# Start-up reordering of the attention and FFN kernel: input loads split and resequenced, PE kept busy through the first tile's attention

A Trainium2 kernel in raw Bass, reviewed for correctness before it was run.

## The reference

~~~python
import numpy as np
import jax
import jax.numpy as jnp
def _softmax(x, axis=-1):
    return jax.nn.softmax(x, axis=axis)
def _gelu(x):
    return jax.nn.gelu(x, approximate=True)
def _silu(x):
    return jax.nn.silu(x)
def _sigmoid(x):
    return jax.nn.sigmoid(x)
def _layernorm(x, axis=-1, eps=1e-05):
    m = jnp.mean(x, axis=axis, keepdims=True)
    v = jnp.var(x, axis=axis, keepdims=True)
    return (x - m) / jnp.sqrt(v + eps)
def _scatter_add(tgt, idx, src, axis=0):
    return tgt.at[idx].add(src)
def _segment_sum(src, seg, n):
    return jax.ops.segment_sum(src, seg, n)
kernel_name = 'mk_xattn_ffn_d1_seqx_r4_77f853'
def setup_inputs(seed: int=0):
    np.random.seed(seed)
    _w = jnp.asarray
    def _rec_inputs():
        import jax
        import jax.numpy as jnp
        _rk = jax.random.key(seed)
        x = 7.22e-05 + 1 * jax.random.normal(jax.random.fold_in(_rk, 1), (8, 256, 256), jnp.float32)
        _lenS = 256 - jax.random.randint(jax.random.fold_in(_rk, 7), (8,), 0, max(1, 256 // 4) + 1, jnp.int32)
        _lenS2 = 256 - jax.random.randint(jax.random.fold_in(_rk, 8), (8,), 0, max(1, 256 // 4) + 1, jnp.int32)
        _ctx_1024P = jax.random.normal(jax.random.fold_in(_rk, 11), (8, 16, 256), jnp.float32)
        _ctx_1024c = jax.random.dirichlet(jax.random.fold_in(_rk, 511), 0.3 * jnp.ones((16,), jnp.float32), (8, 256))
        _ctx_1024t = jnp.einsum('bsk,bkd->bsd', _ctx_1024c, _ctx_1024P)
        _ctx_1024t = _ctx_1024t * jax.lax.rsqrt(jnp.mean(jnp.square(_ctx_1024t)) + 1e-12) * 0.953939
        ctx_1024 = 4.13588e-05 + 0.999923 * (_ctx_1024t + 0.3 * jax.random.normal(jax.random.fold_in(_rk, 611), (8, 256, 256), jnp.float32))
        _validS = jnp.arange(256)[None, :] < _lenS[:, None]
        _validS2 = jnp.arange(256)[None, :] < _lenS2[:, None]
        _causal = jnp.tril(jnp.ones((256, 256), dtype=bool))
        mask_BxS2_ik1 = jnp.where(jnp.broadcast_to(_validS2[:, :], (8, 256)), 1, 0).astype(jnp.int32)
        return (x, ctx_1024, mask_BxS2_ik1)
    x, ctx_1024, mask_BxS2_ik1 = _rec_inputs()
    def _L0_xattn_setup():
        import jax, jax.numpy as jnp
        import numpy as np
        import math
        B, T, EMB = (4, 512, 256)
        PAD_TAIL = 64
        key = jax.random.key(seed)
        kq, kk, kv = jax.random.split(key, 3)
        query = jax.random.normal(kq, (B, T, EMB), dtype=jnp.float32)
        k = jax.random.normal(kk, (B, T, EMB), dtype=jnp.float32)
        value = jax.random.normal(kv, (B, T, EMB), dtype=jnp.float32)
        attention_mask = jnp.concatenate([jnp.ones((B, T - PAD_TAIL), dtype=jnp.int32), jnp.zeros((B, PAD_TAIL), dtype=jnp.int32)], axis=1)
        return {'query': query, 'key': k, 'value': value, 'attention_mask': attention_mask}
    _L0_xattn_all = _L0_xattn_setup()
    _L0_xattn_in = {k: v for k, v in _L0_xattn_all.items() if k in ()}
    del _L0_xattn_all
    def _L0_ffn_setup():
        import jax, jax.numpy as jnp
        import numpy as np
        D_IN, D_HID = (256, 1024)
        def _ternary(key, shape):
            return jax.random.randint(key, shape, -1, 2).astype(jnp.float32)
        def _tlin(x, w, s):
            return jnp.einsum('bsi,oi->bso', x, w) * s
        key = jax.random.key(seed)
        ks = jax.random.split(key, 12)
        inv = lambda fan: 1.0 / np.sqrt(fan).astype(np.float32)
        return {'x': jax.random.normal(ks[0], (4, 512, D_IN), dtype=jnp.float32), 'w1_w': _ternary(ks[1], (D_HID, D_IN)), 'w1_s': jax.random.uniform(ks[2], (D_HID,), dtype=jnp.float32) * inv(D_IN), 'w2_w': _ternary(ks[3], (D_HID, D_IN)), 'w2_s': jax.random.uniform(ks[4], (D_HID,), dtype=jnp.float32) * inv(D_IN), 'h1_w': _ternary(ks[5], (D_HID, D_HID)), 'h1_s': jax.random.uniform(ks[6], (D_HID,), dtype=jnp.float32) * inv(D_HID), 'h2_w': _ternary(ks[7], (D_HID, D_HID)), 'h2_s': jax.random.uniform(ks[8], (D_HID,), dtype=jnp.float32) * inv(D_HID), 'w3_w': _ternary(ks[9], (D_IN, D_HID)), 'w3_s': jax.random.uniform(ks[10], (D_IN,), dtype=jnp.float32) * inv(D_HID)}
    _L0_ffn_all = _L0_ffn_setup()
    _L0_ffn_in = {k: v for k, v in _L0_ffn_all.items() if k in ('w1_w', 'w1_s', 'w2_w', 'w2_s', 'h1_w', 'h1_s', 'h2_w', 'h2_s', 'w3_w', 'w3_s')}
    del _L0_ffn_all
    return {'x': x, 'ctx_1024': ctx_1024, 'mask_BxS2_ik1': mask_BxS2_ik1, 'L0_ffn_w1_w': _L0_ffn_in['w1_w'], 'L0_ffn_w1_s': _L0_ffn_in['w1_s'], 'L0_ffn_w2_w': _L0_ffn_in['w2_w'], 'L0_ffn_w2_s': _L0_ffn_in['w2_s'], 'L0_ffn_h1_w': _L0_ffn_in['h1_w'], 'L0_ffn_h1_s': _L0_ffn_in['h1_s'], 'L0_ffn_h2_w': _L0_ffn_in['h2_w'], 'L0_ffn_h2_s': _L0_ffn_in['h2_s'], 'L0_ffn_w3_w': _L0_ffn_in['w3_w'], 'L0_ffn_w3_s': _L0_ffn_in['w3_s']}
def reference(x, ctx_1024, mask_BxS2_ik1, L0_ffn_w1_w, L0_ffn_w1_s, L0_ffn_w2_w, L0_ffn_w2_s, L0_ffn_h1_w, L0_ffn_h1_s, L0_ffn_h2_w, L0_ffn_h2_s, L0_ffn_w3_w, L0_ffn_w3_s):
    import jax
    import jax.numpy as jnp
    def _L0_xattn_ref(query, key, value, attention_mask):
        import jax, jax.numpy as jnp
        import numpy as np
        import math
        B, T, EMB = (4, 512, 256)
        PAD_TAIL = 64
        Bq, Tq, emb = query.shape
        Tk = key.shape[1]
        scale = 1.0 / math.sqrt(emb)
        scores = jnp.einsum('bqd,bkd->bqk', query, key) * scale
        neg_inf = jnp.float32(-jnp.inf)
        if Tq == Tk:
            causal = jnp.triu(jnp.ones((Tq, Tk), dtype=bool), k=1)
            scores = jnp.where(causal[None, :, :], neg_inf, scores)
        key_pad = (attention_mask == 0)[:, None, :]
        scores = jnp.where(key_pad, neg_inf, scores)
        attn = jax.nn.softmax(scores, axis=-1)
        out = jnp.einsum('bqk,bkd->bqd', attn, value)
        return out
    def _L0_ffn_ref(x, w1_w, w1_s, w2_w, w2_s, h1_w, h1_s, h2_w, h2_s, w3_w, w3_s):
        import jax, jax.numpy as jnp
        import numpy as np
        D_IN, D_HID = (256, 1024)
        def _ternary(key, shape):
            return jax.random.randint(key, shape, -1, 2).astype(jnp.float32)
        def _tlin(x, w, s):
            return jnp.einsum('bsi,oi->bso', x, w) * s
        h = jax.nn.silu(_tlin(x, w1_w, w1_s)) * _tlin(x, w2_w, w2_s)
        h = jax.nn.gelu(_tlin(h, h1_w, h1_s), approximate=False)
        h = jax.nn.gelu(_tlin(h, h2_w, h2_s), approximate=False)
        return _tlin(h, w3_w, w3_s)
    x = x + _L0_xattn_ref(_layernorm(x, axis=-1), ctx_1024, ctx_1024, mask_BxS2_ik1)
    x = x + _L0_ffn_ref(_layernorm(x, axis=-1), L0_ffn_w1_w, L0_ffn_w1_s, L0_ffn_w2_w, L0_ffn_w2_s, L0_ffn_h1_w, L0_ffn_h1_s, L0_ffn_h2_w, L0_ffn_h2_s, L0_ffn_w3_w, L0_ffn_w3_s)
    return x
_drawn_inputs = setup_inputs
def setup_inputs(seed=0):
    import zlib
    import numpy as np
    out = dict(_drawn_inputs(seed))
    spreads = {}
    factors = {}
    for name, (base, spread) in spreads.items():
        noise = np.random.default_rng([zlib.crc32(name.encode()), seed]).standard_normal(out[name].shape)
        drawn = base * np.exp(spread * noise) if base else spread * noise
        out[name] = jnp.asarray(drawn.astype(out[name].dtype))
    for name, factor in factors.items():
        out[name] = (out[name] * factor).astype(out[name].dtype)
    return out
~~~

## The kernel before

This version passed the check below.

~~~python
from contextlib import ExitStack
import concourse.bass as bass
from concourse import mybir
F32 = mybir.dt.float32
F32R = mybir.dt.float32r
BF16 = mybir.dt.bfloat16
I32 = mybir.dt.int32
U16 = mybir.dt.uint16
ALU = mybir.AluOpType
ACT = mybir.ActivationFunctionType
RADD = bass.bass_isa.ReduceOp.add
P = 128
BATCH, SEQ, EMB, HID = 8, 256, 256, 1024
PAIR = 2
TOK = PAIR * SEQ
TILES = BATCH // PAIR
ROWS = TOK // P
EC = EMB // P
HC = HID // P
KEYS = P + SEQ
EPS = 1e-5
SCALE = float(EMB) ** -0.5
MASKED = -1.5e38
FLOOR = -1.0e37
PIECE = 1024
GU_P = 2 * EC * HID // PIECE
H_P = HC * HID // PIECE
DOWN_P = HC * EMB // PIECE
PIECES = GU_P + 2 * H_P + DOWN_P
GATE_UP_A, GATE_UP_B, HID1A, HID1B, HID2A, HID2B, HID2C, DOWN = range(8)
HID1_CHUNKS = {HID1A: (0, 4), HID1B: (4, 8)}
HID2_CHUNKS = {HID2A: (0, 3), HID2B: (3, 5), HID2C: (5, 8)}
SPANS = {GATE_UP_A: (0, GU_P // 2), GATE_UP_B: (GU_P // 2, GU_P), DOWN: (PIECES - DOWN_P, PIECES)}
SPANS.update({seg: (GU_P + a, GU_P + b) for seg, (a, b) in HID1_CHUNKS.items()})
SPANS.update({seg: (GU_P + H_P + a, GU_P + H_P + b) for seg, (a, b) in HID2_CHUNKS.items()})
RING = 6
CH = 3 * HC
def xattn_ffn(nc, x, ctx_rows_d, ctx_cols_d, mask_d, weights_d, scales_d, down_scale_d, out):
    staged_d = nc.dram_tensor("weights_staged", [PIECES, P, PIECE], F32).ap()
    x_v = x.rearrange("(t r p) d -> t p r d", p=P, r=ROWS)
    ctx_v = ctx_rows_d.rearrange("(t r p) d -> t p r d", p=P, r=ROWS)
    out_v = out.rearrange("(t r p) d -> t p r d", p=P, r=ROWS)
    stack = ExitStack()
    with stack:
        def sb(name, shape, dt=F32):
            return stack.enter_context(nc.sbuf_tensor(name, shape, dt))
        def sem(name):
            return stack.enter_context(nc.semaphore(name))
        weights = sb("weights", [P, PIECES, PIECE], F32R)
        h_hi = [sb(f"h_hi{n}", [P, HC, TOK], F32R) for n in range(2)]
        h_lo = [sb(f"h_lo{n}", [P, HC, TOK], F32R) for n in range(2)]
        xn_hi = sb("xn_hi", [P, EC, TOK], F32R)
        xn_lo = sb("xn_lo", [P, EC, TOK], F32R)
        x_in = sb("x_in", [P, ROWS, EMB])
        x_attn = sb("x_attn", [P, ROWS, EMB])
        residual = sb("residual", [P, ROWS, EMB])
        ctx_rows = sb("ctx_rows", [P, ROWS, EMB])
        ctx_cols = sb("ctx_cols", [P, EC, TOK])
        mask = sb("mask", [P, PAIR, KEYS])
        work = sb("work", [P, ROWS * EMB])
        turned = sb("turned", [P, EC * TOK])
        gate = sb("gate", [P, 2, TOK])
        act32 = sb("act32", [P, 3, TOK])
        down_scale = sb("down_scale", [P, EMB])
        scales = sb("scales", [P, 4, HC])
        ident = sb("ident", [P, P])
        tri = sb("tri", [P, P])
        scaled = sb("scaled", [P, 2, EMB])
        low_sums = sb("low_sums", [P, PIECES])
        seg_flags = sb("seg_flags", [P, len(SPANS)])
        stats = sb("stats", [P, ROWS, 6])
        mean_var = sb("mean_var", [P, ROWS, 2])
        var_eps = sb("var_eps", [P, ROWS])
        rstd = sb("rstd", [P, ROWS])
        minus_half = sb("minus_half", [P, ROWS])
        row_max = sb("row_max", [P, ROWS])
        neg_max = sb("neg_max", [P, ROWS])
        row_sum = sb("row_sum", [P, ROWS])
        warm_in = sb("warm_in", [P, 1])
        warm = sb("warm", [P, 2])
        inv_sum = sb("inv_sum", [P, ROWS])
        xn = work[:].rearrange("p (r d) -> p r d", r=ROWS)
        probs = work[:, 0:PAIR * KEYS].rearrange("p (b k) -> p b k", b=PAIR)
        q_cols = turned[:].rearrange("p (b c t) -> p b c t", b=PAIR, c=EC)
        test_out = scaled[:].rearrange("p n d -> p (n d)").bitcast(BF16)
        probs_t = turned[:, 0:PAIR * KEYS].rearrange("p (b k) -> p b k", b=PAIR)
        gate_scale, up_scale, h1_scale, h2_scale = (scales[:, n] for n in range(4))
        att = [stack.enter_context(nc.psum_tensor(f"att{n}", [P, 512], F32)) for n in range(2)]
        ring = [stack.enter_context(nc.psum_tensor(f"ring{n}", [P, 512], F32)) for n in range(RING)]
        staged = [sem(f"staged{n}") for n in range(PIECES)]
        loaded = [sem(f"loaded{n}") for n in range(PIECES)]
        consts_in = sem("consts_in")
        x_loaded = sem("x_loaded")
        ctx_loaded = sem("ctx_loaded")
        mask_loaded = sem("mask_loaded")
        out_stored = sem("out_stored")
        ident_made = sem("ident_made")
        tri_made = sem("tri_made")
        pool_step = sem("pool_step")
        rstd_ready = sem("rstd_ready")
        flag_ready = sem("flag_ready")
        low_summed = sem("low_summed")
        q_evacuated = sem("q_evacuated")
        probs_ready = sem("probs_ready")
        xn_hi_ready = sem("xn_hi_ready")
        residual_set = sem("residual_set")
        gate_done = sem("gate_done")
        hi_done = sem("hi_done")
        gelu_done = sem("gelu_done")
        stats_step = sem("stats_step")
        moments = sem("moments")
        xn_ready = sem("xn_ready")
        maxed = sem("maxed")
        mask_step = sem("mask_step")
        mask_made = sem("mask_made")
        neg_ready = sem("neg_ready")
        inv_ready = sem("inv_ready")
        probs_evac = sem("probs_evac")
        x_attn_done = sem("x_attn_done")
        xn_split = sem("xn_split")
        gated = sem("gated")
        hi_made = sem("hi_made")
        split = sem("split")
        down_free = sem("down_free")
        result_done = sem("result_done")
        q_turned = sem("q_turned")
        scores_done = sem("scores_done")
        probs_turned = sem("probs_turned")
        attended = sem("attended")
        xn_turned = sem("xn_turned")
        gate_mm = sem("gate_mm")
        up_mm = sem("up_mm")
        hid_mm = sem("hid_mm")
        down_mm = sem("down_mm")
        def half(b, q):
            return (b, slice(0, P)) if q == 0 else (b, slice(P, KEYS))
        block = stack.enter_context(nc.Block())
        @block.sync
        def _(sp):
            def load_context(t):
                sp.dma_start(ctx_cols[:], ctx_cols_d[t]).then_inc(ctx_loaded, 16)
                sp.dma_start(ctx_rows[:], ctx_v[t]).then_inc(ctx_loaded, 16)
            def load_mask(t):
                sp.dma_start(mask[:].bitcast(I32), mask_d[t].partition_broadcast(P)).then_inc(mask_loaded, 16)
            def load_next(t):
                sp.wait_ge(x_attn_done, ROWS * t)
                sp.dma_start(x_in[:], x_v[t]).then_inc(x_loaded, 16)
                load_context(t)
                sp.wait_ge(maxed, ROWS * t)
                load_mask(t)
            def stage(n):
                sp.dma_start(staged_d[n], weights_d[n]).then_inc(staged[n], 16)
            def load_piece(n):
                sp.wait_ge(staged[n], 16)
                sp.dma_start(weights[:, n].bitcast(F32), staged_d[n]).then_inc(loaded[n], 16)
            def store(t):
                for r in range(ROWS):
                    sp.wait_ge(result_done, ROWS * t + r + 1)
                    sp.dma_start(out_v[t][:, r], residual[:, r]).then_inc(out_stored, 16)
            ahead = 4
            sp.dma_start(x_in[:], x_v[0]).then_inc(x_loaded, 16)
            load_mask(0)
            sp.dma_start(ctx_cols[:], ctx_cols_d[0]).then_inc(ctx_loaded, 16)
            stage(0)
            stage(1)
            sp.dma_start(ctx_rows[:], ctx_v[0]).then_inc(ctx_loaded, 16)
            sp.dma_start(scales[:], scales_d).then_inc(consts_in, 16)
            sp.dma_start(down_scale[:], down_scale_d.partition_broadcast(P)).then_inc(consts_in, 16)
            stage(2)
            stage(3)
            for n in range(PIECES):
                load_piece(n)
                if n + ahead < PIECES:
                    stage(n + ahead)
                if n == SPANS[HID1A][1] - 1:
                    load_next(1)
            with sp.Fori(0, TILES - 2) as t:
                load_next(t + 2)
                store(t)
            for t in range(TILES - 2, TILES):
                store(t)
            sp.wait_ge(out_stored, 16 * ROWS * TILES)
        @block.gpsimd
        def _(pool):
            steps = [0]
            def chain(ins):
                ins.then_inc(pool_step, 1)
                steps[0] += 1
                pool.wait_ge(pool_step, steps[0])
            chain(nc.gpsimd.memset(ident[:], 0.0))
            nc.gpsimd.affine_select(out=ident[:], in_=ident[:], compare_op=ALU.not_equal, fill=1.0, base=0,
                                    pattern=[[-1, P]], channel_multiplier=1).then_inc(ident_made, 1)
            nc.gpsimd.memset(minus_half[:], -0.5).then_inc(ident_made, 1)
            chain(nc.gpsimd.memset(tri[:], 0.0))
            nc.gpsimd.affine_select(out=tri[:], in_=tri[:], compare_op=ALU.is_ge, fill=MASKED, base=0,
                                    pattern=[[-1, P]], channel_multiplier=1).then_inc(tri_made, 1)
            pool.wait_ge(ident_made, 2)
            def make_rstd(t, norm, rows=range(ROWS)):
                pool.wait_ge(moments, ROWS * (2 * t + norm) + rows[-1] + 1)
                cols = slice(rows[0], rows[-1] + 1)
                chain(nc.gpsimd.tensor_scalar(var_eps[:, cols], mean_var[:, cols, 1], 1.0, EPS, ALU.mult, ALU.add))
                nc.gpsimd.tensor_tensor(rstd[:, cols], var_eps[:, cols], minus_half[:, cols], op=ALU.pow
                                        ).then_inc(rstd_ready, len(rows))
            def combine_flag(seg):
                first, end = SPANS[seg]
                pool.wait_ge(low_summed, end)
                while end - first > 1:
                    h = (end - first) // 2
                    chain(nc.gpsimd.tensor_tensor(low_sums[:, first:first + h], low_sums[:, first:first + h],
                                                  low_sums[:, end - h:end], op=ALU.add))
                    end -= h
                nc.gpsimd.partition_all_reduce(seg_flags[:, seg:seg + 1], low_sums[:, first:first + 1], P, RADD
                                               ).then_inc(flag_ready, 1)
            for norm in range(2):
                for b in range(PAIR):
                    make_rstd(0, norm, range(2 * b, 2 * b + 2))
                if norm == 0:
                    combine_flag(GATE_UP_A)
            combine_flag(GATE_UP_B)
            combine_flag(HID1A)
            make_rstd(1, 0)
            for seg in (HID1B, HID2A, HID2B, HID2C):
                combine_flag(seg)
            make_rstd(1, 1)
            combine_flag(DOWN)
            for t in range(2, TILES):
                make_rstd(t, 0)
                make_rstd(t, 1)
        @block.scalar
        def _(act):
            def test_piece(n):
                act.wait_ge(loaded[n], 16)
                if n:
                    act.wait_ge(low_summed, n)
                low = weights[:, n].bitcast(U16)[:, 0:2 * PIECE:2]
                nc.scalar.activation(test_out, low, ACT.Copy, accum_out=low_sums[:, n:n + 1]
                                     ).then_inc(low_summed, 1)
            def evacuate_q(t):
                for b in range(PAIR):
                    act.wait_ge(q_turned, PAIR * t + b + 1)
                    nc.scalar.activation(turned[:, b * 512:(b + 1) * 512], att[b][:], ACT.Copy, scale=SCALE
                                         ).then_inc(q_evacuated, 1)
            def exponentials(t):
                for n in range(ROWS):
                    b, cols = half(n // 2, n % 2)
                    if n % 2 == 0:
                        act.wait_ge(neg_ready, PAIR * t + b + 1)
                    nc.scalar.activation(probs[:, b, cols], probs[:, b, cols], ACT.Exp, bias=neg_max[:, n:n + 1],
                                         accum_out=row_sum[:, n:n + 1]).then_inc(probs_ready, 1)
            def split_xn(t):
                for b in range(PAIR):
                    act.wait_ge(xn_turned, PAIR * t + b + 1)
                    nc.scalar.activation(xn_hi[:, :, b * SEQ:(b + 1) * SEQ],
                                         att[b][:].rearrange("p (c t) -> p c t", c=EC), ACT.Copy
                                         ).then_inc(xn_hi_ready, 1)
            def set_residual(t):
                act.wait_ge(x_attn_done, ROWS * (t + 1))
                if not isinstance(t, int) or t > 0:
                    act.wait_ge(out_stored, 16 * ROWS * t)
                nc.scalar.activation(residual[:], x_attn[:], ACT.Copy).then_inc(residual_set, 1)
            def hi_part(t, c):
                act.wait_ge(gated, HC * t + c + 1)
                nc.scalar.activation(h_hi[0][:, c], act32[:, c % 3], ACT.Copy).then_inc(hi_done, 1)
            def first_layer(t, tests=()):
                for c in range(HC + 1):
                    if c < HC:
                        act.wait_ge(gate_mm, HC * t + c + 1)
                        if c >= 2 or not isinstance(t, int) or t > 0:
                            act.wait_ge(gated, HC * t + c - 1)
                        nc.scalar.activation(gate[:, c % 2], ring[2 * c % RING][:], ACT.Silu,
                                             scale=gate_scale[:, c:c + 1]).then_inc(gate_done, 1)
                    if c >= 1:
                        hi_part(t, c - 1)
                    if c % 2 == 0 and tests:
                        test_piece(tests.pop(0))
            def gelu(t, layer, c):
                n = HC * (layer + 1) + c
                scale = (h1_scale, h2_scale)[layer]
                act.wait_ge(hid_mm, 2 * HC * t + HC * layer + c + 1)
                act.wait_ge(split, CH * t + n - 2)
                nc.scalar.activation(act32[:, n % 3], ring[(2 * HC + HC * layer + c) % RING][:], ACT.Gelu,
                                     scale=scale[:, c:c + 1]).then_inc(gelu_done, 1)
            def tile(t, tests=None, more=True):
                tests = tests or {}
                first_layer(t, tests.get("first layer", []))
                for layer in range(2):
                    for c in range(HC):
                        gelu(t, layer, c)
                        if (layer, c) == (0, 0):
                            set_residual(t)
                        for n in tests.get((layer, c), []):
                            test_piece(n)
                        if more and (layer, c) == (0, HID1_CHUNKS[HID1A][1] - 1):
                            evacuate_q(t + 1)
                        if more and (layer, c) == (0, HC - 1):
                            exponentials(t + 1)
                if more:
                    split_xn(t + 1)
                    nc.scalar.activation(warm[:, 1:2], warm_in[:], ACT.Silu)
            act.wait_ge(down_free, ROWS)
            nc.scalar.activation(warm[:, 0:1], warm_in[:], ACT.Exp)
            evacuate_q(0)
            exponentials(0)
            for n in range(*SPANS[GATE_UP_A]):
                test_piece(n)
            split_xn(0)
            for n in range(*SPANS[GATE_UP_B]):
                test_piece(n)
            act.wait_ge(consts_in, 32)
            tests = {"first layer": list(range(*SPANS[HID1A]))}
            n = SPANS[HID1A][1]
            for at in ((0, 0), (0, 1), (0, 2), (0, 2), (0, 4), (0, 5), (0, 6), (1, 0), (1, 1), (1, 2), (1, 3), (1, 3),
                       (1, 5), (1, 6)):
                tests.setdefault(at, []).append(n)
                n += 1
            tile(0, tests)
            with act.Fori(1, TILES - 1) as t:
                tile(t)
            tile(TILES - 1, more=False)
        @block.vector
        def _(dve):
            def norm_stats(r, src):
                nc.vector.bn_stats(out=stats[:, r], in_=src[:, r]).then_inc(stats_step, 1)
            def wait_stats(t, norm, r):
                dve.wait_ge(stats_step, ROWS * (2 * t + norm) + r + 1)
            def norm_moments(r):
                nc.vector.bn_aggr(out=mean_var[:, r], in_=stats[:, r]).then_inc(moments, 1)
            def normalise(t, norm, src, r):
                if r % 2 == 0:
                    dve.wait_ge(moments, ROWS * (2 * t + norm) + r + 2)
                    dve.wait_ge(rstd_ready, ROWS * (2 * t + norm) + (r + 2 if isinstance(t, int) and t == 0 else ROWS))
                nc.vector.tensor_scalar(xn[:, r], src[:, r], mean_var[:, r, 0:1], rstd[:, r:r + 1],
                                        ALU.subtract, ALU.mult).then_inc(xn_ready, 1)
            def make_mask(t):
                dve.wait_ge(mask_loaded, 16 * (t + 1))
                nc.vector.tensor_scalar(mask[:], mask[:].bitcast(I32), 0.0, MASKED, ALU.is_equal, ALU.mult
                                        ).then_inc(mask_step, 1)
                dve.wait_ge(mask_step, t + 1)
                for b in range(PAIR):
                    for at in (0, KEYS - P):
                        ins = nc.vector.tensor_tensor(mask[:, b, at:at + P], mask[:, b, at:at + P], tri[:],
                                                      op=ALU.add)
                ins.then_inc(mask_made, 1)
            def wait_scores(t):
                dve.wait_ge(mask_made, t + 1)
                dve.wait_ge(scores_done, PAIR * (t + 1))
            def mask_and_max(t, b):
                for n in (2 * b, 2 * b + 1):
                    _, cols = half(b, n % 2)
                    nc.vector.tensor_tensor_reduce(out=probs[:, b, cols], in0=att[b][:, cols], in1=mask[:, b, cols],
                                                   scale=1.0, scalar=FLOOR, op0=ALU.add, op1=ALU.max,
                                                   accum_out=row_max[:, n:n + 1]).then_inc(maxed, 1)
                dve.wait_ge(maxed, ROWS * t + 2 * b + 2)
                nc.vector.tensor_scalar(neg_max[:, 2 * b:2 * b + 2], row_max[:, 2 * b:2 * b + 2], -1.0, None, ALU.mult
                                        ).then_inc(neg_ready, 1)
            def evacuate_probs(t):
                for b in range(PAIR):
                    dve.wait_ge(probs_turned, PAIR * t + b + 1)
                    nc.vector.tensor_copy(probs_t[:, b], att[b][:, 0:KEYS]).then_inc(probs_evac, 1)
            def add_attention(t, b):
                dve.wait_ge(probs_ready, ROWS * t + 2 * b + 2)
                nc.vector.reciprocal(inv_sum[:, 2 * b:2 * b + 2], row_sum[:, 2 * b:2 * b + 2]).then_inc(inv_ready, 1)
                dve.wait_ge(inv_ready, PAIR * t + b + 1)
                if b == 0 and (not isinstance(t, int) or t > 0):
                    dve.wait_ge(residual_set, t)
                dve.wait_ge(attended, PAIR * t + b + 1)
                for r in (2 * b, 2 * b + 1):
                    nc.vector.scalar_tensor_tensor(out=x_attn[:, r], in0=att[b][:, (r % 2) * EMB:][:, 0:EMB],
                                                   scalar=inv_sum[:, r:r + 1], in1=x_in[:, r],
                                                   op0=ALU.mult, op1=ALU.add).then_inc(x_attn_done, 1)
                dve.wait_ge(x_attn_done, ROWS * t + 2 * b + 2)
                for r in (2 * b, 2 * b + 1):
                    norm_stats(r, x_attn)
            def split_xn(t):
                for b in range(PAIR):
                    toks = slice(b * SEQ, (b + 1) * SEQ)
                    dve.wait_ge(xn_hi_ready, PAIR * t + b + 1)
                    nc.vector.tensor_tensor(xn_lo[:, :, toks], att[b][:].rearrange("p (c t) -> p c t", c=EC),
                                            xn_hi[:, :, toks].bitcast(F32), op=ALU.subtract).then_inc(xn_split, 1)
            def lo_part(t, n, buf, c):
                nc.vector.tensor_tensor(h_lo[buf][:, c], act32[:, n % 3], h_hi[buf][:, c].bitcast(F32),
                                        op=ALU.subtract).then_inc(split, 1)
            def first_layer(t):
                for c in range(HC + 1):
                    if c < HC:
                        dve.wait_ge(up_mm, HC * t + c + 1)
                        dve.wait_ge(gate_done, HC * t + c + 1)
                        if not isinstance(t, int) or CH * t + c - 2 > 0:
                            dve.wait_ge(split, CH * t + c - 2)
                        nc.vector.scalar_tensor_tensor(out=act32[:, c % 3], in0=ring[(2 * c + 1) % RING][:],
                                                       scalar=up_scale[:, c:c + 1], in1=gate[:, c % 2],
                                                       op0=ALU.mult, op1=ALU.mult).then_inc(gated, 1)
                    if c >= 1:
                        dve.wait_ge(hi_done, HC * t + c)
                        lo_part(t, c - 1, 0, c - 1)
            def split_hidden(t, layer, c):
                n = HC * (layer + 1) + c
                buf = (layer + 1) % 2
                dve.wait_ge(gelu_done, 2 * HC * t + HC * layer + c + 1)
                nc.vector.tensor_copy(h_hi[buf][:, c], act32[:, n % 3]).then_inc(hi_made, 1)
                dve.wait_ge(hi_made, 2 * HC * t + HC * layer + c + 1)
                lo_part(t, n, buf, c)
            def results(t):
                dve.wait_ge(residual_set, t + 1)
                for r in range(ROWS):
                    bank = ring[(4 * HC + r) % RING]
                    dve.wait_ge(down_mm, ROWS * t + r + 1)
                    if r >= 2:
                        dve.wait_ge(result_done, ROWS * t + r - 1)
                    nc.vector.tensor_tensor(scaled[:, r % 2], bank[:, 0:EMB], down_scale[:], op=ALU.mult
                                            ).then_inc(down_free, 1)
                    dve.wait_ge(down_free, ROWS * (t + 1) + r + 1)
                    nc.vector.tensor_tensor(residual[:, r], residual[:, r], scaled[:, r % 2], op=ALU.add
                                            ).then_inc(result_done, 1)
            def tile(t, more=True):
                first_layer(t)
                for layer in range(2):
                    for c in range(HC):
                        at = (layer, c) if more else None
                        if at == (0, 1):
                            wait_stats(t + 1, 0, ROWS - 1)
                        if at == (0, HC - 1):
                            wait_scores(t + 1)
                        if at == (1, HID2_CHUNKS[HID2C][0]):
                            wait_stats(t + 1, 1, ROWS - 1)
                        split_hidden(t, layer, c)
                        if at == (0, 0):
                            dve.wait_ge(x_loaded, 16 * (t + 2))
                            for r in range(ROWS):
                                norm_stats(r, x_in)
                        if at in ((0, 1), (1, HID2_CHUNKS[HID2C][0])):
                            for r in range(ROWS):
                                norm_moments(r)
                        if at == (0, 1):
                            make_mask(t + 1)
                        if at == (0, 2):
                            for r in range(ROWS):
                                normalise(t + 1, 0, x_in, r)
                        if at == (0, HC - 1):
                            for b in range(PAIR):
                                mask_and_max(t + 1, b)
                        if at == (1, HID2_CHUNKS[HID2A][1] - 1):
                            evacuate_probs(t + 1)
                        if at == (1, HID2_CHUNKS[HID2B][1] - 1):
                            for b in range(PAIR):
                                add_attention(t + 1, b)
                        if at == (1, HID2_CHUNKS[HID2C][0] + 1):
                            for r in range(ROWS):
                                normalise(t + 1, 1, x_attn, r)
                if more:
                    split_xn(t + 1)
                results(t)
            nc.vector.memset(warm_in[:], 0.0).then_inc(down_free, ROWS)
            dve.wait_ge(x_loaded, 16)
            for b in range(PAIR):
                for r in (2 * b, 2 * b + 1):
                    norm_stats(r, x_in)
                for r in (2 * b, 2 * b + 1):
                    wait_stats(0, 0, r)
                    norm_moments(r)
            for r in range(2):
                normalise(0, 0, x_in, r)
            dve.wait_ge(tri_made, 1)
            make_mask(0)
            for r in range(2, ROWS):
                normalise(0, 0, x_in, r)
            dve.wait_ge(mask_made, 1)
            for b in range(PAIR):
                dve.wait_ge(scores_done, b + 1)
                mask_and_max(0, b)
            evacuate_probs(0)
            for b in range(PAIR):
                add_attention(0, b)
                for r in (2 * b, 2 * b + 1):
                    wait_stats(0, 1, r)
                    norm_moments(r)
            for r in range(ROWS):
                normalise(0, 1, x_attn, r)
            split_xn(0)
            dve.wait_ge(consts_in, 32)
            tile(0)
            with dve.Fori(1, TILES - 1) as t:
                tile(t)
            tile(TILES - 1, more=False)
        @block.tensor
        def _(pe):
            def turn_rows(t, norm, done):
                for b in range(PAIR):
                    for r in (2 * b, 2 * b + 1):
                        pe.wait_ge(xn_ready, ROWS * (2 * t + norm) + r + 1)
                        for c in range(EC):
                            at = c * SEQ + r % 2 * P
                            ins = nc.tensor.transpose(att[b][:, at:at + P], xn[:, r, c * P:(c + 1) * P], ident[:])
                    ins.then_inc(done, 1)
            def scores(t):
                pe.wait_ge(ctx_loaded, 32 * (t + 1))
                for b in range(PAIR):
                    pe.wait_ge(q_evacuated, PAIR * t + b + 1)
                    for q in range(2):
                        _, cols = half(b, q)
                        for c in range(EC):
                            ins = nc.tensor.matmul(att[b][:, cols], q_cols[:, b, c, q * P:(q + 1) * P],
                                                   ctx_cols[:, c, b * SEQ:b * SEQ + (q + 1) * P],
                                                   start=(c == 0), stop=(c == EC - 1))
                    ins.then_inc(scores_done, 1)
            def turn_probs(t):
                for b in range(PAIR):
                    pe.wait_ge(probs_ready, ROWS * t + 2 * b + 2)
                    for n in range(KEYS // P):
                        ins = nc.tensor.transpose(att[b][:, n * P:(n + 1) * P], probs[:, b, n * P:(n + 1) * P],
                                                  ident[:])
                    ins.then_inc(probs_turned, 1)
            def attend(t):
                for b in range(PAIR):
                    pe.wait_ge(probs_evac, PAIR * t + b + 1)
                    for q in range(2):
                        for k in range(q + 1):
                            n = k + q
                            ins = nc.tensor.matmul(att[b][:, q * EMB:(q + 1) * EMB],
                                                   probs_t[:, b, n * P:(n + 1) * P], ctx_rows[:, 2 * b + k],
                                                   start=(k == 0), stop=(k == q))
                    ins.then_inc(attended, 1)
            def gate_and_up(t, chunks, dt):
                for c in chunks:
                    if c == 0:
                        pe.wait_ge(xn_split, PAIR * (t + 1))
                    elif c in (1, 2):
                        pe.wait_ge(down_free, ROWS * t + 2 * c)
                    else:
                        pe.wait_ge(gated, HC * t + c - 2)
                    for which, done in ((0, gate_mm), (1, up_mm)):
                        bank = ring[(2 * c + which) % RING]
                        for k in range(EC):
                            at = ((c % 2 * 2 + which) * EC + k) * P
                            w = weights[:, c // 2, at:at + P].bitcast(dt)
                            for part in (xn_hi, xn_lo):
                                ins = nc.tensor.matmul(bank[:], w, part[:, k].bitcast(dt),
                                                       start=(k == 0 and part is xn_hi),
                                                       stop=(k == EC - 1 and part is xn_lo))
                        ins.then_inc(done, 1)
            def hidden(t, layer, chunks, dt):
                src = layer % 2
                for c in chunks:
                    if c == 0 and layer == 0:
                        pe.wait_ge(gated, HC * t + HC - 2)
                    elif c == 0:
                        pe.wait_ge(gelu_done, 2 * HC * t + HC - RING + 1)
                    elif c >= RING:
                        pe.wait_ge(gelu_done, 2 * HC * t + HC * layer + c - RING + 1)
                    bank = ring[(2 * HC + HC * layer + c) % RING]
                    for k in range(HC):
                        if c == 0:
                            pe.wait_ge(split, CH * t + HC * layer + k + 1)
                        w = weights[:, GU_P + H_P * layer + c, k * P:(k + 1) * P].bitcast(dt)
                        for part in (h_hi[src], h_lo[src]):
                            ins = nc.tensor.matmul(bank[:], w, part[:, k].bitcast(dt),
                                                   start=(k == 0 and part is h_hi[src]),
                                                   stop=(k == HC - 1 and part is h_lo[src]))
                    ins.then_inc(hid_mm, 1)
            def down(t, dt):
                for r in range(ROWS):
                    bank = ring[(4 * HC + r) % RING]
                    if r == 0:
                        pe.wait_ge(gelu_done, 2 * HC * t + 2 * HC - RING + 1)
                    for k in range(HC):
                        if r == 0:
                            pe.wait_ge(split, CH * t + 2 * HC + k + 1)
                        n, at = divmod(k * EMB, PIECE)
                        w = weights[:, GU_P + 2 * H_P + n, at:at + EMB].bitcast(dt)
                        for part in (h_hi[0], h_lo[0]):
                            ins = nc.tensor.matmul(bank[:, 0:EMB], part[:, k, r * P:(r + 1) * P].bitcast(dt), w,
                                                   start=(k == 0 and part is h_hi[0]),
                                                   stop=(k == HC - 1 and part is h_lo[0]))
                    ins.then_inc(down_mm, 1)
            def segment(seg, products):
                pe.wait_ge(flag_ready, seg + 1)
                flag = pe.value_load(seg_flags[0:1, seg:seg + 1].bitcast(I32), min_val=0, max_val=2**31 - 1)
                with pe.If(flag == 0):
                    products(F32R)
                with pe.Else():
                    products(F32)
            def tile(t, more=True):
                def hidden_segment(seg, layer, span):
                    segment(seg, lambda dt: hidden(t, layer, range(*span), dt))
                segment(GATE_UP_A, lambda dt: gate_and_up(t, range(HC // 2), dt))
                segment(GATE_UP_B, lambda dt: gate_and_up(t, range(HC // 2, HC), dt))
                hidden_segment(HID1A, 0, HID1_CHUNKS[HID1A])
                if more:
                    turn_rows(t + 1, 0, q_turned)
                hidden_segment(HID1B, 0, HID1_CHUNKS[HID1B])
                if more:
                    scores(t + 1)
                hidden_segment(HID2A, 1, HID2_CHUNKS[HID2A])
                if more:
                    turn_probs(t + 1)
                hidden_segment(HID2B, 1, HID2_CHUNKS[HID2B])
                if more:
                    attend(t + 1)
                hidden_segment(HID2C, 1, HID2_CHUNKS[HID2C])
                if more:
                    turn_rows(t + 1, 1, xn_turned)
                segment(DOWN, lambda dt: down(t, dt))
            pe.wait_ge(ident_made, 2)
            turn_rows(0, 0, q_turned)
            scores(0)
            turn_probs(0)
            attend(0)
            turn_rows(0, 1, xn_turned)
            with pe.Fori(0, TILES - 1) as t:
                tile(t)
            tile(TILES - 1, more=False)
def kernel(**inputs):
    import numpy as np
    import concourse.bacc as bacc
    from concourse.bass_utils import run_bass_kernel_spmd
    def chunked(w, chunks):
        w = np.asarray(w)
        return w.reshape(chunks, -1, w.shape[1] // P, P).transpose(0, 3, 2, 1)
    x = np.asarray(inputs["x"]).reshape(BATCH * SEQ, EMB)
    ctx = np.asarray(inputs["ctx_1024"])
    key_mask = np.asarray(inputs["mask_BxS2_ik1"])
    gate_up = np.stack([chunked(inputs["L0_ffn_w1_w"], HC), chunked(inputs["L0_ffn_w2_w"], HC)], axis=2)
    gate_up = gate_up.reshape(GU_P, 2, P, PIECE // 2).transpose(0, 2, 1, 3).reshape(GU_P, P, PIECE)
    hidden = [chunked(inputs[f"L0_ffn_h{n}_w"], HC).reshape(H_P, P, PIECE) for n in (1, 2)]
    down = chunked(inputs["L0_ffn_w3_w"], 1).reshape(P, DOWN_P, PIECE).transpose(1, 0, 2)
    scales = np.stack([np.asarray(inputs[f"L0_ffn_{n}_s"]).reshape(HC, P).T for n in ("w1", "w2", "h1", "h2")], axis=1)
    arrays = {
        "in_x": x,
        "in_ctx_rows": ctx.reshape(BATCH * SEQ, EMB),
        "in_ctx_cols": ctx.reshape(TILES, TOK, EC, P).transpose(0, 3, 2, 1),
        "in_mask": np.concatenate([key_mask[:, 0:P], key_mask], axis=1).reshape(TILES, PAIR * KEYS),
        "in_weights": np.concatenate([gate_up, *hidden, down]),
        "in_scales": scales,
        "in_down_scale": np.asarray(inputs["L0_ffn_w3_s"]),
    }
    arrays = {k: np.ascontiguousarray(a) for k, a in arrays.items()}
    nc = bacc.Bacc("TRN2", target_bir_lowering=False, num_devices=1)
    args = [nc.dram_tensor(k, a.shape, mybir.dt.from_np(a.dtype), kind="ExternalInput").ap() for k, a in arrays.items()]
    out = nc.dram_tensor("out_dram", (BATCH * SEQ, EMB), F32, kind="ExternalOutput").ap()
    xattn_ffn(nc, *args, out)
    results = run_bass_kernel_spmd(nc, [arrays], core_ids=[0])
    return results.results[0]["out_dram"].reshape(BATCH, SEQ, EMB)
~~~

## The change

The change shortens the prologue before the first FFN tile. The x tile arrives in two halves, so statistics on the first two row blocks can begin before the rest lands. The two context layouts get their own semaphores, so scores wait only for columns and attention only for rows, and the constants and next-tile loads move to where they are first needed. Dummy float32r matmuls on a zeroed operand keep the TensorEngine active between the dependent attention steps, and an early Silu moves the activation table switch off the critical path.

~~~diff
--- before.py
+++ after.py
@@ -32,8 +32,9 @@
 HID2_CHUNKS = {HID2A: (0, 3), HID2B: (3, 5), HID2C: (5, 8)}
 SPANS = {GATE_UP_A: (0, GU_P // 2), GATE_UP_B: (GU_P // 2, GU_P), DOWN: (PIECES - DOWN_P, PIECES)}
 SPANS.update({seg: (GU_P + a, GU_P + b) for seg, (a, b) in HID1_CHUNKS.items()})
 SPANS.update({seg: (GU_P + H_P + a, GU_P + H_P + b) for seg, (a, b) in HID2_CHUNKS.items()})
+WARM = (10, 1, 2, 2, 9, 3)
 RING = 6
 CH = 3 * HC
 def xattn_ffn(nc, x, ctx_rows_d, ctx_cols_d, mask_d, weights_d, scales_d, down_scale_d, out):
     staged_d = nc.dram_tensor("weights_staged", [PIECES, P, PIECE], F32).ap()
@@ -90,12 +91,14 @@
         staged = [sem(f"staged{n}") for n in range(PIECES)]
         loaded = [sem(f"loaded{n}") for n in range(PIECES)]
         consts_in = sem("consts_in")
         x_loaded = sem("x_loaded")
-        ctx_loaded = sem("ctx_loaded")
+        ctx_cols_in = sem("ctx_cols_in")
+        ctx_rows_in = sem("ctx_rows_in")
         mask_loaded = sem("mask_loaded")
         out_stored = sem("out_stored")
         ident_made = sem("ident_made")
+        idle_made = sem("idle_made")
         tri_made = sem("tri_made")
         pool_step = sem("pool_step")
         rstd_ready = sem("rstd_ready")
         flag_ready = sem("flag_ready")
@@ -136,19 +139,22 @@
             return (b, slice(0, P)) if q == 0 else (b, slice(P, KEYS))
         block = stack.enter_context(nc.Block())
         @block.sync
         def _(sp):
-            def load_context(t):
-                sp.dma_start(ctx_cols[:], ctx_cols_d[t]).then_inc(ctx_loaded, 16)
-                sp.dma_start(ctx_rows[:], ctx_v[t]).then_inc(ctx_loaded, 16)
+            def load_queries(t):
+                for b in range(PAIR):
+                    rows = slice(2 * b, 2 * b + 2)
+                    sp.dma_start(x_in[:, rows], x_v[t][:, rows]).then_inc(x_loaded, 16)
+                sp.dma_start(ctx_cols[:], ctx_cols_d[t]).then_inc(ctx_cols_in, 16)
             def load_mask(t):
                 sp.dma_start(mask[:].bitcast(I32), mask_d[t].partition_broadcast(P)).then_inc(mask_loaded, 16)
+            def load_values(t):
+                sp.dma_start(ctx_rows[:], ctx_v[t]).then_inc(ctx_rows_in, 16)
             def load_next(t):
                 sp.wait_ge(x_attn_done, ROWS * t)
-                sp.dma_start(x_in[:], x_v[t]).then_inc(x_loaded, 16)
-                load_context(t)
-                sp.wait_ge(maxed, ROWS * t)
+                load_queries(t)
                 load_mask(t)
+                load_values(t)
             def stage(n):
                 sp.dma_start(staged_d[n], weights_d[n]).then_inc(staged[n], 16)
             def load_piece(n):
                 sp.wait_ge(staged[n], 16)
@@ -156,25 +162,31 @@
             def store(t):
                 for r in range(ROWS):
                     sp.wait_ge(result_done, ROWS * t + r + 1)
                     sp.dma_start(out_v[t][:, r], residual[:, r]).then_inc(out_stored, 16)
-            ahead = 4
-            sp.dma_start(x_in[:], x_v[0]).then_inc(x_loaded, 16)
+            load_queries(0)
             load_mask(0)
-            sp.dma_start(ctx_cols[:], ctx_cols_d[0]).then_inc(ctx_loaded, 16)
             stage(0)
             stage(1)
-            sp.dma_start(ctx_rows[:], ctx_v[0]).then_inc(ctx_loaded, 16)
+            load_values(0)
+            load_piece(0)
             sp.dma_start(scales[:], scales_d).then_inc(consts_in, 16)
-            sp.dma_start(down_scale[:], down_scale_d.partition_broadcast(P)).then_inc(consts_in, 16)
-            stage(2)
-            stage(3)
-            for n in range(PIECES):
+            load_piece(1)
+            ahead = 2
+            for n in range(2, 2 + ahead):
+                stage(n)
+            for n in range(2, PIECES):
                 load_piece(n)
                 if n + ahead < PIECES:
                     stage(n + ahead)
+                if n == SPANS[HID1A][0]:
+                    sp.dma_start(down_scale[:], down_scale_d.partition_broadcast(P)).then_inc(consts_in, 16)
                 if n == SPANS[HID1A][1] - 1:
-                    load_next(1)
+                    sp.wait_ge(x_attn_done, ROWS)
+                    load_queries(1)
+                if n == SPANS[HID1B][1] - 1:
+                    load_mask(1)
+                    load_values(1)
             with sp.Fori(0, TILES - 2) as t:
                 load_next(t + 2)
                 store(t)
             for t in range(TILES - 2, TILES):
@@ -300,8 +312,9 @@
             act.wait_ge(down_free, ROWS)
             nc.scalar.activation(warm[:, 0:1], warm_in[:], ACT.Exp)
             evacuate_q(0)
             exponentials(0)
+            nc.scalar.activation(warm[:, 1:2], warm_in[:], ACT.Silu)
             for n in range(*SPANS[GATE_UP_A]):
                 test_piece(n)
             split_xn(0)
             for n in range(*SPANS[GATE_UP_B]):
@@ -352,12 +365,11 @@
                                                    accum_out=row_max[:, n:n + 1]).then_inc(maxed, 1)
                 dve.wait_ge(maxed, ROWS * t + 2 * b + 2)
                 nc.vector.tensor_scalar(neg_max[:, 2 * b:2 * b + 2], row_max[:, 2 * b:2 * b + 2], -1.0, None, ALU.mult
                                         ).then_inc(neg_ready, 1)
-            def evacuate_probs(t):
-                for b in range(PAIR):
-                    dve.wait_ge(probs_turned, PAIR * t + b + 1)
-                    nc.vector.tensor_copy(probs_t[:, b], att[b][:, 0:KEYS]).then_inc(probs_evac, 1)
+            def evacuate_probs(t, b):
+                dve.wait_ge(probs_turned, PAIR * t + b + 1)
+                nc.vector.tensor_copy(probs_t[:, b], att[b][:, 0:KEYS]).then_inc(probs_evac, 1)
             def add_attention(t, b):
                 dve.wait_ge(probs_ready, ROWS * t + 2 * b + 2)
                 nc.vector.reciprocal(inv_sum[:, 2 * b:2 * b + 2], row_sum[:, 2 * b:2 * b + 2]).then_inc(inv_ready, 1)
                 dve.wait_ge(inv_ready, PAIR * t + b + 1)
@@ -424,9 +436,9 @@
                         if at == (1, HID2_CHUNKS[HID2C][0]):
                             wait_stats(t + 1, 1, ROWS - 1)
                         split_hidden(t, layer, c)
                         if at == (0, 0):
-                            dve.wait_ge(x_loaded, 16 * (t + 2))
+                            dve.wait_ge(x_loaded, 32 * (t + 2))
                             for r in range(ROWS):
                                 norm_stats(r, x_in)
                         if at in ((0, 1), (1, HID2_CHUNKS[HID2C][0])):
                             for r in range(ROWS):
@@ -439,9 +451,10 @@
                         if at == (0, HC - 1):
                             for b in range(PAIR):
                                 mask_and_max(t + 1, b)
                         if at == (1, HID2_CHUNKS[HID2A][1] - 1):
-                            evacuate_probs(t + 1)
+                            for b in range(PAIR):
+                                evacuate_probs(t + 1, b)
                         if at == (1, HID2_CHUNKS[HID2B][1] - 1):
                             for b in range(PAIR):
                                 add_attention(t + 1, b)
                         if at == (1, HID2_CHUNKS[HID2C][0] + 1):
@@ -450,26 +463,26 @@
                 if more:
                     split_xn(t + 1)
                 results(t)
             nc.vector.memset(warm_in[:], 0.0).then_inc(down_free, ROWS)
-            dve.wait_ge(x_loaded, 16)
+            nc.vector.memset(h_lo[0][:, 0].bitcast(F32), 0.0).then_inc(idle_made, 1)
             for b in range(PAIR):
+                dve.wait_ge(x_loaded, 16 * (b + 1))
                 for r in (2 * b, 2 * b + 1):
                     norm_stats(r, x_in)
                 for r in (2 * b, 2 * b + 1):
                     wait_stats(0, 0, r)
                     norm_moments(r)
-            for r in range(2):
+            for r in range(ROWS):
                 normalise(0, 0, x_in, r)
             dve.wait_ge(tri_made, 1)
             make_mask(0)
-            for r in range(2, ROWS):
-                normalise(0, 0, x_in, r)
             dve.wait_ge(mask_made, 1)
             for b in range(PAIR):
                 dve.wait_ge(scores_done, b + 1)
                 mask_and_max(0, b)
-            evacuate_probs(0)
+            for b in range(PAIR):
+                evacuate_probs(0, b)
             for b in range(PAIR):
                 add_attention(0, b)
                 for r in (2 * b, 2 * b + 1):
                     wait_stats(0, 1, r)
@@ -492,9 +505,9 @@
                             at = c * SEQ + r % 2 * P
                             ins = nc.tensor.transpose(att[b][:, at:at + P], xn[:, r, c * P:(c + 1) * P], ident[:])
                     ins.then_inc(done, 1)
             def scores(t):
-                pe.wait_ge(ctx_loaded, 32 * (t + 1))
+                pe.wait_ge(ctx_cols_in, 16 * (t + 1))
                 for b in range(PAIR):
                     pe.wait_ge(q_evacuated, PAIR * t + b + 1)
                     for q in range(2):
                         _, cols = half(b, q)
@@ -510,8 +523,9 @@
                         ins = nc.tensor.transpose(att[b][:, n * P:(n + 1) * P], probs[:, b, n * P:(n + 1) * P],
                                                   ident[:])
                     ins.then_inc(probs_turned, 1)
             def attend(t):
+                pe.wait_ge(ctx_rows_in, 16 * (t + 1))
                 for b in range(PAIR):
                     pe.wait_ge(probs_evac, PAIR * t + b + 1)
                     for q in range(2):
                         for k in range(q + 1):
@@ -599,14 +613,24 @@
                 hidden_segment(HID2C, 1, HID2_CHUNKS[HID2C])
                 if more:
                     turn_rows(t + 1, 1, xn_turned)
                 segment(DOWN, lambda dt: down(t, dt))
+            def stay_busy(n):
+                for _ in range(n):
+                    nc.tensor.matmul(ring[RING - 1][:], h_lo[0][:, 0, 0:P], h_lo[0][:, 0], start=True, stop=True)
+            pe.wait_ge(idle_made, 1)
+            stay_busy(WARM[0])
             pe.wait_ge(ident_made, 2)
             turn_rows(0, 0, q_turned)
+            stay_busy(WARM[1])
             scores(0)
+            stay_busy(WARM[2])
             turn_probs(0)
+            stay_busy(WARM[3])
             attend(0)
+            stay_busy(WARM[4])
             turn_rows(0, 1, xn_turned)
+            stay_busy(WARM[5])
             with pe.Fori(0, TILES - 1) as t:
                 tile(t)
             tile(TILES - 1, more=False)
 def kernel(**inputs):
~~~

## The check

The check is the build for the chip, then a run in the instruction-level simulator with its race detector on. The run must end, and the outputs must be finite and agree with the reference within bounds. The ways it can end:

A. it passes
B. a data race: two accesses to the same memory (SBUF, PSUM or DRAM) that nothing orders, a PSUM bank conflict among them
C. a semaphore race: a wait that different increments can meet, or an increment or clear that is not ordered with a wait and can change what the wait sees
D. deadlock or hang: instructions wait on each other for ever, whether the build finds the cycle, the simulator stops, or the run times out
E. NaN or inf turns up in an output or on the way
F. wrong values: finite, but they differ from the reference by more than the check allows
G. a read of memory that was never written or still holds another tile's data, or an access out of bounds
H. the build refuses the kernel: no space, an operand or instruction that the hardware rules do not allow, or a check of the builder such as low-precision accumulation
I. the chip stops the program with an error

## The review, before the run

**x_in and `x_loaded` (least trusted).** `load_queries(0)` issues two DMAs back to back, to `x_in[:, 0:2]` and `x_in[:, 2:4]`. Both end in `.then_inc(x_loaded, 16)`, and SP waits for nothing between them. In the prologue the vector engine does `dve.wait_ge(x_loaded, 16 * (b + 1))`.

For b = 0 the threshold is 16 while up to 32 increments are in flight. The 16 can come from the first half, from the second, or from a mix such as 8 + 8. `norm_stats(0, x_in)` and `norm_stats(1, x_in)` then read rows that nothing proves have landed.

The Trainium skill's DMA page says completion is not FIFO per issuing engine. It also says two in-flight DMAs sharing a semaphore can pass an intermediate wait early. Being on the same SP queue is therefore no defence.

No other DMA wait has this form:
- `staged[n]` and `loaded[n]` are one semaphore per piece.
- `consts_in` is waited at its full 32.
- `out_stored` is waited at whole tiles of 64.
- The old `ctx_loaded` was waited at 32 per tile.

Later x waits are sound. `32 * (t + 2)` is the full total issued so far, and `load_queries(t+1)` follows `x_attn_done >= ROWS * (t + 1)`, after the vector engine has passed the earlier total. Only the b = 0 wait is partial.

**Context semaphores.** `ctx_cols_in` and `ctx_rows_in` get one DMA per tile each. They are waited at `16 * (t + 1)` in `scores` and `attend`. The next load of either follows `x_attn_done`, which depends on `attended`. Safe.

**Mask reload without the `maxed` wait.** The vector engine waits on `maxed` inside `mask_and_max` before it reaches `add_attention`. So `x_attn_done >= ROWS * t` already implies that every mask read is over. For tile 1, SP waits at n = 7 and loads the mask and values at n = 11. Safe.

**Weight staging.** PIECES is 22. Stages 0 and 1 are issued first, then 2 and 3, then n + 2 for n = 2..19, which gives 4..21. All are covered once, and each `load_piece` waits only on its own stage.

**Constants.** The `down_scale` load moves to n = 4, and no wait on a consumer precedes it. Both `consts_in` waits of 32 can be met.

**Deadlock.** SP's wait for `x_attn_done` at n = 7 needs x, mask, both contexts and the prologue only. The ACT exponentials come before its piece tests. Pool needs only pieces 0 and 1 before the second-norm rstd, and both are issued early. No cycle found.

**Warm-up operand.** `h_lo[0][:, 0]` is zeroed, and `idle_made` orders that before PE reads it. The first overwrite is `lo_part(0, 0, 0, 0)`. It follows the vector engine's `up_mm` wait, and `up_mm` is raised by a PE matmul issued after every dummy. No uninitialised read.

**Warm-up bank.** The dummies write `ring[5]`, 512 fp32, exactly one bank, with `start=True`. Its first real use is gate/up chunk c = 2 (2·2 + 1 = 5), on the same in-order PE and again with `start=True`. Nothing reads the bank in between, so there is no bank conflict or stale accumulation.

**float32r operand.** The memset writes through `.bitcast(F32)` and the matmul reads F32R. Every earlier compute producer of an F32R operand wrote F32R, and only DMA wrote through an F32 view. A builder rule on rounded producers is a small risk.

**Early Silu.** `warm[:, 1:2]` is written again at the end of tile 0. ACT's waits on `low_summed` lie between, so the two writes are ordered.

**Prologue order on the vector engine.** All four `normalise` calls now precede `make_mask`. Pool supplies rstd for both pairs without needing the mask. `probs` overlays `xn`, but `scores_done` follows all of PE's transposes of `xn`.

**Numerics.** The mathematics is unchanged. In a run where the first half lands first the values would be right, so the exposure lies with the race detector and not the comparison.

Chances: A 0.21, B 0.08, C 0.59, D 0.02, E 0.01, F 0.01, G 0.01, H 0.06, I 0.01.

Forecast: C

## The result

The version failed with a semaphore race.

~~~text
SemaphoreRace: DVE (I-802) waits for semaphore $145 x_loaded >= 16, which can be met by SP (I-52) (incremented it to 16) and also by SP (I-53) (incremented it to 32): on hardware the wait may pass after either.
~~~

## The repair

A later version passed the same check. Against the failing version:

~~~diff
--- before.py
+++ after.py
@@ -91,7 +91,7 @@
         staged = [sem(f"staged{n}") for n in range(PIECES)]
         loaded = [sem(f"loaded{n}") for n in range(PIECES)]
         consts_in = sem("consts_in")
-        x_loaded = sem("x_loaded")
+        x_loaded = [sem(f"x_loaded{b}") for b in range(PAIR)]
         ctx_cols_in = sem("ctx_cols_in")
         ctx_rows_in = sem("ctx_rows_in")
         mask_loaded = sem("mask_loaded")
@@ -143,7 +143,7 @@
             def load_queries(t):
                 for b in range(PAIR):
                     rows = slice(2 * b, 2 * b + 2)
-                    sp.dma_start(x_in[:, rows], x_v[t][:, rows]).then_inc(x_loaded, 16)
+                    sp.dma_start(x_in[:, rows], x_v[t][:, rows]).then_inc(x_loaded[b], 16)
                 sp.dma_start(ctx_cols[:], ctx_cols_d[t]).then_inc(ctx_cols_in, 16)
             def load_mask(t):
                 sp.dma_start(mask[:].bitcast(I32), mask_d[t].partition_broadcast(P)).then_inc(mask_loaded, 16)
@@ -437,8 +437,9 @@
                             wait_stats(t + 1, 1, ROWS - 1)
                         split_hidden(t, layer, c)
                         if at == (0, 0):
-                            dve.wait_ge(x_loaded, 32 * (t + 2))
                             for r in range(ROWS):
+                                if r % 2 == 0:
+                                    dve.wait_ge(x_loaded[r // 2], 16 * (t + 2))
                                 norm_stats(r, x_in)
                         if at in ((0, 1), (1, HID2_CHUNKS[HID2C][0])):
                             for r in range(ROWS):
@@ -466,7 +467,7 @@
             nc.vector.memset(warm_in[:], 0.0).then_inc(down_free, ROWS)
             nc.vector.memset(h_lo[0][:, 0].bitcast(F32), 0.0).then_inc(idle_made, 1)
             for b in range(PAIR):
-                dve.wait_ge(x_loaded, 16 * (b + 1))
+                dve.wait_ge(x_loaded[b], 16)
                 for r in (2 * b, 2 * b + 1):
                     norm_stats(r, x_in)
                 for r in (2 * b, 2 * b + 1):
~~~

## Why

**The fault.** `load_queries` splits the x load into two DMAs that raise the same semaphore:

`sp.dma_start(x_in[:, rows], x_v[t][:, rows]).then_inc(x_loaded, 16)`

The body runs for b = 0 and b = 1, and SP waits for nothing between the two. The vector engine's prologue then tries to tell the halves apart by count:

`dve.wait_ge(x_loaded, 16 * (b + 1))`

**The arithmetic.** The first trip of the prologue loop waits for 16. By then SP may have both DMAs in flight, worth 16 + 16 = 32. A count of 16 can come from the first half alone, from the second half alone, or from some of each. Only the total 32 proves that a given half has landed.

The tool's message has these numbers: `x_loaded >= 16` can be met by I-52, which took the semaphore to 16, or by I-53, which took it to 32. The prologue's b = 0 wait is the only wait on `x_loaded` with the threshold 16. The second trip waits for 32, and the loop body waits for `32 * (t + 2)`, which is at least 64. The two increments are therefore those of `load_queries(0)`.

**What was exposed.** After the b = 0 wait come `norm_stats(0, x_in)` and `norm_stats(1, x_in)`. The `normalise` calls follow the whole loop, so they come after the wait for 32. The stale read threatens only the statistics of row blocks 0 and 1 of tile 0, which is the first batch element.

**Why the earlier version passed.** It loaded x with one DMA per tile and waited for 16, so one DMA alone could meet the wait. Splitting the DMA and scaling the count by `b + 1` removed that property.

**The repair.** It makes `x_loaded` a list with one semaphore per half. `load_queries` raises `x_loaded[b]`, and the prologue waits with `dve.wait_ge(x_loaded[b], 16)`. One DMA only can bring `x_loaded[0]` to 16 at that point. The next load of that half belongs to tile 1 and is issued after `sp.wait_ge(x_attn_done, ROWS)`, which the vector engine satisfies only after passing both prologue waits.

The loop-body hunk had to change with the list. The combined total `32 * (t + 2)` becomes `dve.wait_ge(x_loaded[r // 2], 16 * (t + 2))`, taken at r = 0 and r = 2. The load for tile t + 2 is issued after `x_attn_done` reaches `ROWS * (t + 2)`, so each of these thresholds also has one possible source. The old combined wait was sound.

This is a cure: each wait now names the DMA whose bytes are read next. Every hunk of the repair belongs to it. Waiting for the full 32 before the first `norm_stats` would also be ordered, at the price of the overlap (not run).

**What the evidence settles and leaves open.** The repair's diff leaves the warm-up matmuls, the zeroing memset, the split context semaphores and the moved constants as they were, and that version passed. None of them fails the check. The message does not show whether the outputs of the failing run would have matched the reference, and no timings are shown.

## On a chip

The fault can do harm on a chip. The Trainium skill's DMA page says the engines of a DMA finish independently, and reports stale partitions on trn2 when two in-flight DMAs shared a semaphore; here the statistics of the first batch element in tile 0 could be taken from bytes not yet loaded. No hardware run of this kernel is shown.

## The review in hindsight

The review was right. The deciding step was to set the threshold against everything that could be in flight: "For b = 0 the threshold is 16 while up to 32 increments are in flight." It also rejected the tempting defence that both DMAs sit on the SP queue, and it checked that the later totals were sound and found only the b = 0 wait partial, so the fault came down to one wait.

One step is left out. The review rightly says a count of 16 leaves `norm_stats(0, x_in)` and `norm_stats(1, x_in)` exposed, but does not follow x_in further. Because all four `normalise` calls come after the loop, they are covered by the wait for 32, and only the statistics could have gone wrong.

Its reserve about the memset through `.bitcast(F32)` feeding a float32r matmul was not borne out. That line is still in the repaired version, which passed.

## What to carry to other kernels

When one DMA is split into several, look at every wait on its semaphore. A threshold below the total that can be in flight does not say which transfer landed, even when all were issued in order from one engine. Give each part that is consumed separately its own semaphore, or wait for the full total. Then check for each wait that the next increment of that semaphore can only be issued after the wait has passed, or after the issuing engine has itself waited for the increments that the wait counts.
